# A change to a kernel

A Trainium2 kernel in raw Bass. Each change is traced through the code before it is run; then its result is given, and at the end why.

## The inputs

The reference program's inputs, by name, type and shape:

~~~text
x: float32 [16, 100, 256]
ctx_1024: float32 [16, 361, 256]
L0_xattn_Wq: float32 [256, 256]
L0_xattn_bq: float32 [256]
L0_xattn_Wk: float32 [256, 256]
L0_xattn_bk: float32 [256]
L0_xattn_Wv: float32 [256, 256]
L0_xattn_bv: float32 [256]
L0_xattn_Wo: float32 [256, 256]
L0_xattn_bo: float32 [256]
L0_ffn_gate_w: float32 [32, 256]
L0_ffn_gate_bias: float32 [32]
L0_ffn_w_gate: float32 [32, 128, 256]
L0_ffn_w_up: float32 [32, 128, 256]
L0_ffn_w_down: float32 [32, 256, 128]
L0_ffn_sh_gate: float32 [256, 256]
L0_ffn_sh_up: float32 [256, 256]
L0_ffn_sh_down: float32 [256, 256]
~~~

## The kernel

This version passes the check below. Parts that the changes do not touch are left out, as marked.

~~~python
import math
from contextlib import ExitStack
import concourse.bass as bass
from concourse import mybir
ALU = mybir.AluOpType
ACT = mybir.ActivationFunctionType
AX = mybir.AxisListType
F32 = mybir.dt.float32
F32R = mybir.dt.float32r
BF16 = mybir.dt.bfloat16
I32 = mybir.dt.int32
U32 = mybir.dt.uint32
P = 128
D = 256
KC = D // P
NB = 16
S = 100
NG = 4
BG = NB // NG
TG = BG * S
T = NB * S
NH = 16
DH = D // NH
RG = 4
NE = 32
NX = NE + 2
FI = 128
NGRP = 8
EPG = NE // NGRP
TOPG = 4
TOPK = 8
EPS = 1e-5
ROUTE_SCALE = 2.5
CST = P + TG + BG
MASKED = -1e30
TAKEN = -3e38
NOWHERE = -2e38
WEIGHT_ORDER = (1, 2, 0)
ID = D
WT = D + 1
ROW = D + 1 + NE
CAP = T + P
DUMMY = NE * CAP
SINK = T
TILES = 132
RING = 12
ROUNDS = TILES // RING
LEVELS = T // P + 1
XR = 8
YR = 4
NSUM = 3
NS = 2 * NG
NS1 = 4
NP = NB // 2
def block_kernel(nc, x, ctx_t, w_attn, w_gate_t, col_bias, row_bias, gate_bias, w_exp, consts, out_t):
    slots = nc.dram_tensor("slots", (DUMMY + P, ROW), F32).ap()
    sums = [nc.dram_tensor(f"sums{i}", (SINK + P, D), F32).ap() for i in range(NSUM)]
    with ExitStack() as top:
        sem = lambda name: top.enter_context(nc.semaphore(name))
        ps = top.enter_context(nc.psum_tensor("ps", [P, 8, 512], F32))
        used = [0]
        def tile(stack, name, shape, dt=F32):
            used[0] += -(-math.prod(shape[1:]) * (2 if dt is BF16 else 4) // 32) * 32
            return stack.enter_context(nc.sbuf_tensor(name, shape, dt))
        keep = lambda name, shape, dt=F32: tile(top, name, shape, dt)
        x_all = keep("x_all", [S, NB, D])
        h_all = keep("h_all", [P, KC, T])
        cst = keep("cst", [P, CST])
        gb = keep("gb", [S, NE])
# ... lines 70 to 80 left out
        thresholds = keep("thresholds", [NE, LEVELS])
        th = keep("th", [S, 2, 2 * NE])
        rt = keep("rt", [S, 6, 2 * NE])
        pair_max = keep("pair_max", [S, 2 * NGRP, 2])
# ... lines 85 to 103 left out
        tmp = lambda name, shape, dt=F32: part.enter_context(nc.sbuf_tensor(name, shape, dt))
# ... lines 105 to 116 left out
        xr = keep("xr", [S, XR, ROW])
        part = ExitStack()
        before = used[0]
# ... lines 120 to 122 left out
        wo = tmp("wo", [P, KC, D])
# ... lines 124 to 126 left out
        wg = tmp("wg", [P, KC, NE])
# ... lines 128 to 133 left out
        ot = tmp("ot", [P, KC, S])
# ... lines 135 to 141 left out
        before = used[0]
# ... lines 143 to 150 left out
        tmp = lambda name, shape, dt=F32: part.enter_context(nc.sbuf_tensor(name, shape, dt))
# ... lines 152 to 161 left out
        w_all = part.enter_context(nc.sbuf_tensor("w_all", [P, NE, 3 * D], F32))
        part.close()
        fin = top.enter_context(nc.sbuf_tensor("fin", [S, NG, NSUM, BG, D], F32))
        y_out = top.enter_context(nc.sbuf_tensor("y_out", [P, NG, KC, TG], F32))
# ... lines 166 to 180 left out
        pv_psum = sem("pv_psum"); rden_ready = sem("rden_ready"); ot_ready = sem("ot_ready")
        proj_psum = sem("proj_psum"); x1_ready = sem("x1_ready")
        st2_done = sem("st2_done"); mv2_done = sem("mv2_done"); var2_ready = sem("var2_ready"); shift_ready = sem("shift_ready")
        rstd2_ready = sem("rstd2_ready"); id_ready = sem("id_ready"); h1_ready = sem("h1_ready")
        ht_psum = sem("ht_psum"); ht_ready = sem("ht_ready")
# ... lines 186 to 188 left out
        rows_out = [sem(f"rows_out{i}") for i in range(XR)]
# ... lines 190 to 205 left out
        batch_cols = lambda B: slice(B * S, (B + 1) * S)
        of_group = lambda ap, g: ap[0:T, :].rearrange("(s b) d -> s b d", b=NB)[:, g * BG:(g + 1) * BG, :]
        def loaded(eng, ap, least, most):
            return nc.values_load_multi_w_load_instructions(
                ap, engines=[eng.engine], min_val=least, max_val=most, bass_reorder=False,
                skip_runtime_bounds_check_because="counts of rows and the clamped table cannot leave the bounds")[1]
        @block.sync
        def _(sp):
            def rows_load(g):
                sp.dma_start(x_all[:, g * BG:(g + 1) * BG, :], x[:, g * BG:(g + 1) * BG, :]).then_inc(x_in[g], 16)
            def context_load(g):
                sp.dma_start(ctx_f[:], ctx_t[:, :, group_cols(g)]).then_inc(ctx_in, 16)
            def experts_load(first, end):
                sp.dma_start(w_all[:, first:end, :], w_exp[2 + first:2 + end].rearrange("e p n -> p e n")).then_inc(expert_in, 16)
# ... lines 220 to 228 left out
            context_load(1)
            sp.dma_start(wg[:], w_gate_t).then_inc(gate_in, 16)
            sp.dma_start(gb[:], gate_bias.rearrange("(o e) -> o e", o=1).to_broadcast([S, NE])).then_inc(gate_in, 16)
            sp.dma_start(wo[:], w_attn[:, 3, :, :]).then_inc(weight_in[3], 16)
            rows_load(2)
            rows_load(3)
# ... lines 235 to 248 left out
            for g, (first, end) in enumerate(((6, 11), (11, 17), (17, 23), (23, 30))):
                sp.wait_ge(pv_psum, BG * (g + 1))
                experts_load(first, end)
                sp.wait_ge(x1_ready, BG * (g + 1))
                sp.dma_start(of_group(sums[0], g), x_all[:, g * BG:(g + 1) * BG, :]).then_inc(x1_out, 16)
            sp.wait_ge(pad_ready, 1)
            for at in loaded(sp, pad_at[0:1, 0:NE // 2], 0, DUMMY):
                sp.dma_start(slots[bass.ds(at, P), :], pad[:]).then_inc(pads_out, 16)
            for b in range(XR):
                sp.wait_ge(rows_out[b], 16 * TOPK * (NB // XR))
            sp.wait_ge(pads_out, 16 * NE)
            sp.wait_ge(pad_out0, 16)
            sp.wait_ge(table_ready, 2)
            def tile_loads(q):
                at = loaded(sp, tab[0:1, 1, bass.ds(q * RING, RING)], 0, DUMMY)
                for s in range(RING):
                    if not isinstance(q, int):
                        sp.wait_ge(added[s % NSUM], 16 * ((q - 1) * (RING // NSUM) + s // NSUM + 1))
                    sp.dma_start(tin[:, s, :], slots[bass.ds(at[s], P), :]).then_inc(row_in[s], 16)
# ... lines 268 to 281 left out
        def _(pool):
# ... lines 283 to 288 left out
            for g in range(NG):
# ... lines 290 to 294 left out
                pool.wait_ge(xn_ready, BG * (g + 1))
                rows = x_all[:, g * BG:(g + 1) * BG, :]
                pool.tensor_tensor(rows, rows, rb_vo[:, 1, :].unsqueeze(1).to_broadcast([S, BG, D]), ALU.add).then_inc(xb_ready, 1)
            pool.memset(pad[:], 0.0).then_inc(zero_pad, 1)
            pool.wait_ge(zero_pad, 1)
            pool.iota(pad[:, ID:ID + 1].bitcast(I32), [[1, 1]], base=SINK, channel_multiplier=1).then_inc(tables_ready, 1)
            pool.memset(ones_b[:], 1.0).then_inc(tables_ready, 1)
            pool.memset(ones_f[:], 1.0).then_inc(tables_ready, 1)
            pool.memset(run[:], 0.0).then_inc(tables_ready, 1)
            pool.iota(ebase[:], [[0, 2], [CAP, NE]], base=1, channel_multiplier=0,
                      allow_small_or_imprecise_dtypes=True).then_inc(tables_ready, 1)
            pool.iota(jota[:], [[1, TILES]], base=0, channel_multiplier=0, allow_small_or_imprecise_dtypes=True).then_inc(tables_ready, 1)
            pool.iota(thresholds[:], [[P, LEVELS]], base=0, channel_multiplier=0,
                      allow_small_or_imprecise_dtypes=True).then_inc(tables_ready, 1)
            def row_numbers(B):
                if B >= XR:
                    pool.wait_ge(rows_out[B % XR], 16 * TOPK * (B // XR))
                pool.iota(xr[:, B % XR, ID:ID + 1].bitcast(I32), [[1, 1]], base=B, channel_multiplier=NB).then_inc(id_ready, 1)
                pool.wait_ge(var2_ready, B + 1)
                pool.tensor_tensor(rstd2[:, B % 4:B % 4 + 1], ve2[:, B % 4:B % 4 + 1], minus_half[:, 0:1], ALU.pow).then_inc(rstd2_ready, 1)
            def rows_to_experts(B):
                pool.wait_ge(dest_ready, B // 2 + 1)
                for r in range(TOPK):
                    pool.indirect_dma_start(slots[:], bass.IndirectOffsetOnAxis(ap=dest[:, B % XR, r:r + 1], axis=0),
                                            xr[:, B % XR, :], None).then_inc(rows_out[B % XR], 16)
            pool.wait_ge(xt_lo_ready, NG)
            pool.wait_ge(v_psum, 2 * NG)
            pool.wait_ge(q_psum, KC * NG)
            for B in range(NB):
                row_numbers(B)
                if B >= 5:
                    rows_to_experts(B - 5)
            for B in range(NB - 5, NB):
                rows_to_experts(B)
            pool.wait_ge(zero_out, 16 * (2 * NSUM - 1))
            pool.wait_ge(x1_out, 16 * NG)
            for j in range(TILES):
                pool.wait_ge(yt_ready, j + 1)
                if j >= NSUM:
                    pool.wait_ge(added[j % NSUM], 16 * (j // NSUM))
                pool.indirect_dma_start(sums[j % NSUM][:], bass.IndirectOffsetOnAxis(ap=tin[:, j % RING, ID:ID + 1].bitcast(U32), axis=0),
                                        ysb[:, j % YR, :], None, compute_op=ALU.add, bounds_check=SINK - 1,
                                        oob_is_err=False).then_inc(added[j % NSUM], 16)
        @block.scalar
        def _(a):
            def context(g):
                a.wait_ge(ctx_in, 16 * (g + 1))
                a.activation(ctx_hi[:], ctx_f[:], ACT.Copy).then_inc(ctx_hi_ready, 1)
# ... lines 343 to 367 left out
            def exps(B, r):
                a.wait_ge(diff_ready, RG * B + r + 1)
                a.activation(prob[:, B % 2, r, :], prob[:, B % 2, r, :], ACT.Exp, scale=DH ** -0.5).then_inc(prob_ready, 1)
            def turned_out(B, r):
                a.wait_ge(pt_psum, RG * B + r + 1)
                if r == 0 and B:
                    a.wait_ge(pv_psum, B)
                a.activation(pt[:, r, :], ps[0:S, 4 + r % 2, 0:TG], ACT.Copy).then_inc(pt_ready, 1)
            def second_norm(B):
                a.wait_ge(shift_ready, B + 1)
                a.wait_ge(id_ready, B + 1)
                a.activation(xr[:, B % XR, 0:D], x_all[:, B, :], ACT.Identity, bias=nmr2[:, B % 4:B % 4 + 1],
                             scale=rstd2[:, B % 4:B % 4 + 1]).then_inc(h1_ready, 1)
            def rows_turned(B):
                a.wait_ge(ht_psum, B + 1)
                a.activation(h_all[:, :, batch_cols(B)], ps[:, 7, D:D + KC * S].rearrange("p (k q) -> p k q", k=KC),
                             ACT.Copy).then_inc(ht_ready, 1)
            def tanh_of_logits(B, bank, col):
                a.wait_ge(logit_psum, B + 1)
                if B >= 4 and B % 2 == 0:
                    a.wait_ge(weights_ready, B // 2 - 1)
                a.activation(th[:, B // 2 % 2, B % 2 * NE:(B % 2 + 1) * NE], ps[0:S, bank, col:col + NE], ACT.Tanh,
                             scale=0.5).then_inc(tanh_ready, 1)
            for i in range(NB):
                exps(i, 0)
                exps(i, 1)
                if i >= 4:
                    a.wait_ge(pt_psum, RG * i + 1)
                    tanh_of_logits(i - 4, 4, TG)
                turned_out(i, 0)
                exps(i, 2)
                turned_out(i, 1)
                exps(i, 3)
                turned_out(i, 2)
                turned_out(i, 3)
                if i >= 2:
                    second_norm(i - 2)
                if i >= 3:
                    rows_turned(i - 3)
            def shared_tanh(n):
                a.wait_ge(sg_psum, n + 1)
                if n >= 2:
                    a.wait_ge(sy_psum, n - 1)
                a.activation(sh_act[:, n % 2, :], ps[:, 4 * (n % 2), 0:TG], ACT.Tanh, scale=0.5).then_inc(sg_tanh, 1)
            tanh_of_logits(12, 4, TG)
            second_norm(14)
            rows_turned(13)
            shared_tanh(0)
            second_norm(15)
            tanh_of_logits(13, 4, TG)
            rows_turned(14)
            shared_tanh(1)
            tanh_of_logits(14, 7, D + KC * S)
            rows_turned(15)
            tanh_of_logits(15, 7, D + KC * S)
            for n in range(2, NS1):
                shared_tanh(n)
            a.wait_ge(pad_ready, 1)
            for at in loaded(a, pad_at[0:1, NE // 2:NE], 0, DUMMY):
                a.dma_start(slots[bass.ds(at, P), :], pad[:]).then_inc(pads_out, 16)
            def gate(q, s):
                j = q * RING + s
                a.wait_ge(gu_psum, j + 1)
                a.activation(opened_t[:, s % 2, :], ps[:, 2 + s % 2, 0:FI], ACT.Tanh, scale=0.5).then_inc(tanh_e, 1)
            def act_turned(j, s):
                a.wait_ge(at_psum, j + 1)
                if not (isinstance(j, int) and j < 2):
                    a.wait_ge(yt_psum, j - 1)
                a.activation(ats[:, s % 2, :], ps[:, 4 + s % 2, 0:P], ACT.Copy).then_inc(at_ready, 1)
            def rows_done(j, q, s):
                a.wait_ge(yt_psum, j + 1)
                if not (isinstance(j, int) and j < YR):
                    back = s - YR
                    a.wait_ge(added[back % NSUM], 16 * (q * (RING // NSUM) + back // NSUM + 1))
                a.activation(ysb[:, s % YR, :], ps[:, 6 + s % 2, 0:D], ACT.Copy).then_inc(yt_ready, 1)
            def turn(q, s):
                j = q * RING + s
                first = isinstance(q, int) and q == 0
                gate(q, s)
                if not (first and s < 1):
                    act_turned(j - 1, s - 1)
                if not (first and s < 2):
                    rows_done(j - 2, q if s >= 2 else q - 1, (s - 2) % RING)
            for s in range(RING):
# ... lines 452 to 461 left out
        def _(v):
            def group_stats(g):
                v.wait_ge(x_in[g], 16)
                for j in range(BG):
                    v.bn_stats(st[:, j, :], x_all[:, g * BG + j, :]).then_inc(st_done, 1)
                v.wait_ge(st_done, BG * (g + 1))
                for j in range(BG):
                    v.bn_aggr(mv[:, j, :], st[:, j, :]).then_inc(mv_done, 1)
                v.wait_ge(mv_done, BG * (g + 1))
                v.tensor_scalar(ve[:], mv[:, :, 1], EPS, None, ALU.add).then_inc(var_ready, 1)
            def normalise_group(g):
                v.wait_ge(rstd_ready, g + 1)
                for j in range(BG):
                    v.tensor_scalar(xn[:, j, :], x_all[:, g * BG + j, :], mv[:, j, 0:1], rstd[:, j:j + 1],
                                    ALU.subtract, ALU.mult).then_inc(xn_ready, 1)
            def projections(g):
# ... lines 478 to 482 left out
                for m in range(KC):
                    v.wait_ge(k_even_ready, KC * g + m + 1)
                    v.tensor_scalar(k_g[g][:, m, 1, :], ps[:, m, 0:TG], cb_qk[:, 1, m:m + 1], parity[:, 1:2],
                                    ALU.add, ALU.mult).then_inc(k_odd_ready, 1)
                if more:
                    normalise_group(g + 1)
                for j in range(BG):
# ... lines 490 to 492 left out
                    v.tensor_tensor(v_g[g][:, j, :].rearrange("p (n a d) -> p n a d", a=4, d=DH)[:, :, 0::3, :],
                                    by_head(ps[0:S, 4 + j // 2, (j % 2) * D:(j % 2 + 1) * D]), by_head(rb_vo[:, 0, :]),
                                    ALU.add).then_inc(v_ready, 1)
            group_stats(0)
            normalise_group(0)
            v.wait_ge(const_in, 16)
            v.tensor_reduce(parity[:], ident.rearrange("p (r t d) -> p t r d", t=2, d=DH), AX.XY, ALU.add).then_inc(parity_ready, 1)
            for i, matrix in enumerate(WEIGHT_ORDER):
                v.wait_ge(w_hi_ready, i + 1)
# ... lines 502 to 508 left out
            v.tensor_scalar(upper_b[:], mask_f[0:S, 0:S], 0.0, None, ALU.is_lt).then_inc(masks_ready, 1)
            v.scalar_tensor_tensor(upto[:], mask_f[0:NE, 0:NE], 0.0, ident[0:NE, 0:NE], ALU.is_lt, ALU.add).then_inc(masks_ready, 1)
            def maximum(B):
                v.wait_ge(score_psum, B + 1)
                for i in range(2):
                    v.tensor_reduce(nm[:, 8 * i:8 * i + 8].rearrange("p (r n) -> p r n", r=2),
                                    ps[0:S, 2 * i:2 * i + 2, 0:TG].rearrange("p r (n k) -> p r n k", k=S), AX.X, ALU.max,
                                    negate=True).then_inc(max_ready, 1)
            def differences(B):
                if B >= 2:
                    v.wait_ge(pt_psum, RG * (B - 1))
                for r in range(RG):
                    v.wait_ge(max_ready, 2 * B + r // 2 + 1)
                    v.tensor_tensor(prob[:, B % 2, r, :].rearrange("p (n k) -> p n k", k=S),
                                    ps[0:S, r, 0:TG].rearrange("p (n k) -> p n k", k=S),
                                    nm[:, 4 * r:4 * r + 4].unsqueeze(2).to_broadcast([S, 4, S]), ALU.add).then_inc(diff_ready, 1)
            def residual(B):
                v.wait_ge(xb_ready, B // BG + 1)
                v.wait_ge(proj_psum, B + 1)
                if B >= 2:
                    v.wait_ge(ht_ready, B - 1)
                v.tensor_tensor(x_all[:, B, :], ps[0:S, 7, 0:D], x_all[:, B, :], ALU.add).then_inc(x1_ready, 1)
                v.wait_ge(x1_ready, B + 1)
                v.bn_stats(st2[:], x_all[:, B, :]).then_inc(st2_done, 1)
                v.wait_ge(st2_done, B + 1)
                if B >= 4:
                    v.wait_ge(h1_ready, B - 3)
                v.bn_aggr(mv2[:, B % 4, :], st2[:]).then_inc(mv2_done, 1)
                v.wait_ge(mv2_done, B + 1)
                v.tensor_scalar(ve2[:, B % 4:B % 4 + 1], mv2[:, B % 4, 1:2], EPS, None, ALU.add).then_inc(var2_ready, 1)
            def shift(B):
                v.wait_ge(rstd2_ready, B + 1)
                v.scalar_tensor_tensor(nmr2[:, B % 4:B % 4 + 1], mv2[:, B % 4, 0:1], -1.0, rstd2[:, B % 4:B % 4 + 1], ALU.mult,
                                       ALU.mult).then_inc(shift_ready, 1)
            def outputs_scaled(B):
                v.wait_ge(pv_psum, B + 1)
                v.reciprocal(rden[:], ps[:, 6, KC * S:2 * KC * S].rearrange("p (m q) -> p m q", m=KC)).then_inc(rden_ready, 1)
                v.wait_ge(rden_ready, B + 1)
                v.tensor_tensor(ot[:], ps[:, 6, 0:KC * S].rearrange("p (m q) -> p m q", m=KC), rden[:], ALU.mult).then_inc(ot_ready, 1)
            done = [0]
            def then(*instructions):
                for i in instructions:
                    i.then_inc(step, 1)
                done[0] += len(instructions)
                v.wait_ge(step, done[0])
            def route(p):
                R = lambda i: rt[:, i, :]
                by_batch = lambda ap: ap.rearrange("p (b e) -> p b e", e=NE)
                by_group = lambda ap: ap.rearrange("p (n e) -> p n e", e=EPG)
                v.wait_ge(tanh_ready, 2 * p + 2)
                if p == 0:
                    v.wait_ge(gate_in, 32)
                then(v.tensor_scalar(R(1), th[:, p % 2, :], 0.5, 0.5, ALU.mult, ALU.add))
                then(v.tensor_tensor(by_batch(R(2)), by_batch(R(1)), gb[:].unsqueeze(1).to_broadcast([S, 2, NE]), ALU.add))
                pairs = R(2).rearrange("p (n t) -> p n t", t=2)
                then(v.tensor_tensor(pair_max[:].rearrange("p n t -> p (n t)"), pairs[:, :, 0], pairs[:, :, 1], ALU.max),
                     v.tensor_tensor(pair_min[:].rearrange("p n t -> p (n t)"), pairs[:, :, 0], pairs[:, :, 1], ALU.min))
                then(v.tensor_tensor(gs[:, 0, :], pair_max[:, :, 0], pair_max[:, :, 1], ALU.max),
                     v.tensor_tensor(gs[:, 1, :], pair_max[:, :, 0], pair_max[:, :, 1], ALU.min),
                     v.tensor_tensor(gs[:, 2, :], pair_min[:, :, 0], pair_min[:, :, 1], ALU.max))
                then(v.tensor_tensor(gs[:, 1, :], gs[:, 1, :], gs[:, 2, :], ALU.max))
                then(v.tensor_tensor(gs[:, 0, :], gs[:, 0, :], gs[:, 1, :], ALU.add))
                groups_of = lambda i, b: gs[:, i, b * NGRP:(b + 1) * NGRP]
                then(*[v.max(best[:, b, :], groups_of(0, b)) for b in range(2)])
                then(v.tensor_scalar(best[:, :, TOPG:], best[:, :, TOPG:], NOWHERE, None, ALU.min))
                then(*[v.match_replace(groups_of(2, b), best[:, b, :], groups_of(0, b), TAKEN) for b in range(2)])
                then(v.scalar_tensor_tensor(by_group(R(3)), gs[:, 2, :].unsqueeze(2).to_broadcast([S, 2 * NGRP, EPG]), TAKEN,
                                            by_group(R(2)), ALU.is_equal, ALU.mult))
                of_batch = lambda i, b: rt[:, i, b * NE:(b + 1) * NE]
                then(*[v.max(best_e[:, b, :], of_batch(3, b)) for b in range(2)])
                then(*[v.match_replace(of_batch(4, b), best_e[:, b, :], of_batch(3, b), TAKEN) for b in range(2)])
                v.tensor_scalar(mask_m[:].rearrange("p b e -> p (b e)"), R(4), TAKEN, None, ALU.is_equal).then_inc(mask_ready, 1)
                then(v.scalar_tensor_tensor(R(3), R(4), TAKEN, R(1), ALU.is_equal, ALU.mult))
                then(v.tensor_reduce(wsum[:, 0, :], by_batch(R(3)), AX.X, ALU.add))
                then(v.tensor_scalar(wsum[:, 1, :], wsum[:, 0, :], 1e-20, None, ALU.add))
                then(v.reciprocal(wsum[:, 0, :], wsum[:, 1, :]))
                v.wait_ge(h1_ready, 2 * p + 2)
                slot = 2 * p % XR
                v.scalar_tensor_tensor(xr[:, slot:slot + 2, WT:], by_batch(R(3)), ROUTE_SCALE / 2,
                                       wsum[:, 0, :].unsqueeze(2).to_broadcast([S, 2, NE]), ALU.mult, ALU.mult).then_inc(weights_ready, 1)
            def positions_read(p):
                if p == 0:
                    v.wait_ge(tables_ready, 7)
                v.wait_ge(pos_psum, p + 1)
                by_batch = lambda ap: ap.rearrange("p (b e) -> p b e", e=NE)
                v.tensor_tensor(by_batch(rt[:, 5, :]), by_batch(ps[0:S, 6, TG:TG + 2 * NE]), ebase[:], ALU.add).then_inc(pos_ready, 1)
            def destinations(p):
                slot = 2 * p % XR
                v.wait_ge(pos_ready, p + 1)
                then(v.scalar_tensor_tensor(rt[:, 0, :], rt[:, 4, :], TAKEN, rt[:, 5, :], ALU.is_equal, ALU.mult))
                then(*[v.max(best_d[:, b, :], rt[:, 0, b * NE:(b + 1) * NE]) for b in range(2)])
                v.wait_ge(weights_ready, p + 1)
                v.tensor_scalar(dest[:, slot:slot + 2, :], best_d[:], -1.0, None, ALU.add).then_inc(dest_ready, 1)
                if p + 1 < NP:
                    then(v.tensor_tensor(run_mid[:], mask_m[:, 0, :], mask_m[:, 1, :], ALU.add))
                    v.tensor_tensor(run[:], run[:], run_mid[:], ALU.add).then_inc(run_ready, 1)
            for i in range(NB):
                maximum(i)
                differences(i)
                if i >= 2:
                    residual(i - 2)
                if i >= 6 and i % 2 == 0:
                    route(i // 2 - 3)
                if i >= 2:
                    shift(i - 2)
                if i >= 1:
                    v.wait_ge(pv_psum, i)
                    if i >= 7 and i % 2 == 1:
                        positions_read((i - 7) // 2)
                    outputs_scaled(i - 1)
                if i >= 7 and i % 2 == 1:
                    destinations((i - 7) // 2)
            def shared_gate(n):
                s = n % 2
                v.wait_ge(sg_tanh, n + 1)
                v.scalar_tensor_tensor(sh_act[:, s, :], sh_act[:, s, :], 1.0, ps[:, 4 * s, 0:TG], ALU.add, ALU.mult).then_inc(sg_open, 1)
                v.wait_ge(sg_open, n + 1)
                v.scalar_tensor_tensor(sh_act[:, s, :], sh_act[:, s, :], 0.5, ps[:, 4 * s + 1, 0:TG], ALU.mult, ALU.mult).then_inc(sg_act, 1)
            def shared_out(c):
                v.wait_ge(sy_psum, 2 * c + 2)
                v.tensor_copy(y_sh[:, :, group_cols(c)], ps[:, 2:2 + KC, 0:TG]).then_inc(sy_ready, 1)
            residual(14)
            outputs_scaled(15)
            shift(14)
            route(5)
            residual(15)
            shift(15)
            shared_gate(0)
            positions_read(5)
            destinations(5)
            route(6)
            shared_gate(1)
            positions_read(6)
            destinations(6)
            route(7)
            positions_read(7)
            destinations(7)
            v.wait_ge(count_psum, 1)
            v.scalar_tensor_tensor(pad_at[:], ps[0:1, 6, 0:NE], -1.0, ebase[0:1, 0, :], ALU.add, ALU.add).then_inc(pad_ready, 1)
            then(v.tensor_tensor(over[:], ps[0:NE, 6, 64:64 + LEVELS], thresholds[:], ALU.is_gt))
            then(v.tensor_reduce(tiles_e[:], over[:], AX.X, ALU.add))
            v.tensor_scalar(shift_e[:], tiles_e[:], -float(P), float(CAP), ALU.mult, ALU.add).then_inc(tiles_ready, 1)
            shared_gate(2)
            v.wait_ge(begun_psum, 1)
            v.tensor_tensor(begun[:], jota[:], ps[0:NE, 6, 0:TILES], ALU.is_ge).then_inc(begun_ready, 1)
            shared_out(0)
            v.wait_ge(table_psum, 1)
            v.tensor_scalar(tab[:, 0, :], ps[0:1, 6, 0:TILES], float(NE - 1), None, ALU.min).then_inc(table_ready, 1)
            then(v.scalar_tensor_tensor(tab_mid[:], jota[0:1, :], float(P), ps[0:1, 6, TILES:2 * TILES], ALU.mult, ALU.add))
            v.tensor_scalar(tab[:, 1, :], tab_mid[:], float(DUMMY), None, ALU.min).then_inc(table_ready, 1)
            shared_gate(3)
            shared_out(1)
            def rows_turned(j, s):
                v.wait_ge(lt_psum, j + 1)
                if not (isinstance(j, int) and j < 2):
                    v.wait_ge(gu_psum, j - 1)
                v.tensor_copy(hts[:, s % 2], ps[:, s % 2, 0:KC * P].rearrange("p (k t) -> p k t", k=KC)).then_inc(lt_ready, 1)
            def gate(j, s, e):
                v.wait_ge(tanh_e, j + 1)
                v.scalar_tensor_tensor(opened_t[:, 2 + s % 2, :], opened_t[:, s % 2, :], 1.0, ps[:, 2 + s % 2, 0:FI], ALU.add,
                                       ALU.mult).then_inc(opened, 1)
                v.wait_ge(opened, j + 1)
                if not (isinstance(j, int) and j < 2):
                    v.wait_ge(at_psum, j - 1)
                v.scalar_tensor_tensor(act_t[:, s % 2, :], opened_t[:, 2 + s % 2, :], tin[:, s, bass.ds(e + WT, 1)],
                                       ps[:, 2 + s % 2, FI:2 * FI], ALU.mult, ALU.mult).then_inc(gated, 1)
            def round_of(q, last):
                e = loaded(v, tab[0:1, 0, bass.ds(q * RING, RING)], 0, NE - 1)
                for s in range(RING):
                    if not (last and s + 2 >= RING):
                        rows_turned(q * RING + s + 2, s)
                    gate(q * RING + s, s, e[s])
# ... lines 681 to 693 left out
            def sum_added(a, g):
                v.wait_ge(fin_in[a][g], 16)
                if a == 1:
                    v.wait_ge(fin_in[0][g], 16)
                else:
                    v.wait_ge(fin_sum[a - 1], g + 1)
                v.tensor_tensor(fin[:, g, 0], fin[:, g, 0], fin[:, g, a], ALU.add).then_inc(fin_sum[a], 1)
            for a in range(1, NSUM - 1):
                for g in range(NG):
                    sum_added(a, g)
            sum_added(NSUM - 1, 0)
            for g in range(NG):
# ... lines 706 to 710 left out
                for m in range(KC):
                    v.tensor_tensor(y_out[:, g, m, :], ps[:, 2 * g + m, 0:TG], y_sh[:, m, group_cols(g)], ALU.add).then_inc(y_ready, 1)
        @block.tensor
        def _(t):
            def product(out, pairs):
                n = 3 * len(pairs)
                i = 0
                for w_h, w_l, m_h, m_l in pairs:
                    for w, m in ((w_h, m_h), (w_h, m_l), (w_l, m_h)):
                        last = t.matmul(out, w, m, start=(i == 0), stop=(i == n - 1))
                        i += 1
                return last
# ... lines 723 to 758 left out
            def scores(B):
                if B:
                    t.wait_ge(diff_ready, RG * B)
                for r in range(RG):
                    t.matmul(ps[0:S, r, 0:TG], ident_b[:], mask_b[:], start=True, stop=False, skip_group_check=True)
                cols = batch_cols(B % BG)
                for m in range(KC):
                    for r in range(RG):
                        rows = slice(32 * r, 32 * r + 32)
                        last = t.matmul(ps[0:S, r, 2 * m * S:2 * (m + 1) * S], q_g[B // BG][rows, m, cols],
                                        k_g[B // BG][rows, m, :, cols], start=False, stop=True, skip_group_check=True)
                last.then_inc(score_psum, 1)
            def logits(B, bank, col):
                t.wait_ge(ht_ready, B + 1)
                for k in range(KC):
                    last = t.matmul(ps[0:S, bank, col:col + NE], h_all[:, k, batch_cols(B)], wg[:, k, :], start=(k == 0),
                                    stop=(k == KC - 1), skip_group_check=True)
                last.then_inc(logit_psum, 1)
            def turn(B, r):
                n = RG * B + r
                t.wait_ge(prob_ready, n + 1)
                if n >= 2:
                    t.wait_ge(pt_ready, n - 1)
                if r == 0 and B >= 4:
                    logits(B - 4, 4, TG)
                if r == 2 and B >= 4:
                    t.wait_ge(tanh_ready, B - 3)
                for j in range(4):
                    last = t.transpose(ps[0:S, 4 + r % 2, j * S:(j + 1) * S], prob[:, B % 2, r, j * S:(j + 1) * S], ident[0:S, 0:S])
                last.then_inc(pt_psum, 1)
            def positions(p):
                t.wait_ge(mask_ready, p + 1)
                if p:
                    t.wait_ge(run_ready, p)
                else:
                    t.wait_ge(tables_ready, 7)
                    t.wait_ge(masks_ready, 2)
                cols = lambda b, n: ps[0:S, 6, TG + b * NE:TG + (b + n) * NE]
                t.matmul(cols(0, 2), upper_b[:], mask_m[:].rearrange("p b e -> p (b e)"), start=True, stop=False, skip_group_check=True)
                for b in range(2):
                    t.matmul(cols(b, 1), ones_b[:, 0:S], run[:], start=False, stop=(b == 0), skip_group_check=True)
                return t.matmul(cols(1, 1), ones_b[:, 0:S], mask_m[:, 0, :], start=False, stop=True, skip_group_check=True)
            def values(B):
                t.wait_ge(pt_ready, RG * (B + 1))
                if B:
                    t.wait_ge(ot_ready, B)
                for m in range(KC):
                    for p in range(2):
                        for r in range(RG):
                            h = 8 * m + 2 * r + p
                            t.matmul(ps[32 * r:32 * r + 32, 6, m * S:(m + 1) * S], v_g[B // BG][:, B % BG, 32 * h:32 * h + 32],
                                     pt[:, r, (2 * m + p) * S:(2 * m + p + 1) * S], start=(p == 0), stop=(p == 1),
                                     skip_group_check=True)
                if B >= 6 and B % 2 == 0:
                    positions(B // 2 - 3).then_inc(pos_psum, 1)
                for p in range(2):
                    for r in range(RG):
                        last = t.matmul(ps[32 * r:32 * r + 32, 6, KC * S:2 * KC * S], ones_pad[:, p, :],
                                        pt[:, r, :].rearrange("k (m p q) -> k m p q", m=KC, p=2)[:, :, p, :],
                                        start=(p == 0), stop=(p == 1), skip_group_check=True)
                last.then_inc(pv_psum, 1)
            def project(B):
                t.wait_ge(ot_ready, B + 1)
                if B:
                    t.wait_ge(x1_ready, B)
                for k in range(KC):
                    last = t.matmul(ps[0:S, 7, 0:D], ot[:, k, :], wo[:, k, :], start=(k == 0), stop=(k == KC - 1),
                                    skip_group_check=True)
                last.then_inc(proj_psum, 1)
            def turn_rows(B):
                t.wait_ge(h1_ready, B + 1)
                if B >= 14:
                    t.wait_ge(x1_ready, NB)
                    t.wait_ge(ht_ready, B)
                for k in range(KC):
                    last = t.transpose(ps[:, 7, D + k * S:D + (k + 1) * S], xr[:, B % XR, k * P:(k + 1) * P], ident[0:S, 0:S])
                last.then_inc(ht_psum, 1)
            t.wait_ge(const_cast, 2)
            t.wait_ge(weight_in[3], 16)
            t.wait_ge(gate_in, 32)
            t.wait_ge(k_odd_ready, KC * NG)
            t.wait_ge(v_ready, NB)
            t.wait_ge(q_ready, KC * NG)
            t.wait_ge(pads_ready, 4 + NG)
            scores(0)
            for i in range(NB):
                turn(i, 0)
                turn(i, 1)
                if i + 1 < NB:
                    scores(i + 1)
                turn(i, 2)
                turn(i, 3)
                if i:
                    project(i - 1)
                if i >= 3:
                    turn_rows(i - 3)
                values(i)
            def shared_gate_up(n):
                c, e = n // 2, n % 2
                if n == 0:
                    t.wait_ge(shared_in, 16)
                    t.wait_ge(diff_ready, RG * NB)
                if n == 1:
                    t.wait_ge(pt_ready, RG * NB)
                    t.wait_ge(tanh_ready, 14)
                if n >= 2:
                    t.wait_ge(sg_act, n - 1)
                t.wait_ge(ht_ready, BG * (c + 1))
                for part_of in range(2):
                    for k in range(KC):
                        last = t.matmul(ps[:, 4 * (n % 2) + part_of, 0:TG], w_sh[:, e, (2 * part_of + k) * P:(2 * part_of + k + 1) * P],
                                        h_all[:, k, group_cols(c)], start=(k == 0), stop=(k == KC - 1))
                last.then_inc(sg_psum, 1)
            def shared_down(n):
                c, e = n // 2, n % 2
                t.wait_ge(sg_act, n + 1)
                if e == 0 and c:
                    t.wait_ge(sy_ready, c)
                for m in range(KC):
                    last = t.matmul(ps[:, 2 + m, 0:TG], w_sh[:, e, 2 * D + m * P:2 * D + (m + 1) * P], sh_act[:, n % 2, :],
                                    start=(e == 0), stop=(e == 1), skip_group_check=True)
                last.then_inc(sy_psum, 1)
            logits(12, 4, TG)
            project(15)
            turn_rows(13)
            shared_gate_up(0)
            t.wait_ge(tanh_ready, 13)
            logits(13, 4, TG)
            t.wait_ge(ot_ready, NB)
            positions(5).then_inc(pos_psum, 1)
            turn_rows(14)
            shared_gate_up(1)
            logits(14, 7, D + KC * S)
            t.wait_ge(tanh_ready, 15)
            turn_rows(15)
            shared_down(0)
            logits(15, 7, D + KC * S)
            t.wait_ge(dest_ready, 6)
            positions(6).then_inc(pos_psum, 1)
            shared_gate_up(2)
            shared_down(1)
            t.wait_ge(dest_ready, 7)
            positions(7).then_inc(pos_psum, 1)
            t.wait_ge(dest_ready, 8)
            for i, m in enumerate((run[:], mask_m[:, 0, :], mask_m[:, 1, :])):
                t.matmul(ps[0:1, 6, 0:NE], ones_b[:, 0:1], m, start=(i == 0), stop=(i == 2), skip_group_check=True)
            for i, m in enumerate((run[:], mask_m[:, 0, :], mask_m[:, 1, :])):
                last = t.matmul(ps[0:NE, 6, 64:64 + LEVELS], m, ones_b[:, 0:LEVELS], start=(i == 0), stop=(i == 2), skip_group_check=True)
# ... lines 907 to 920 left out
            def turn_tile(q, s, j):
                if not (isinstance(j, int) and j < 2):
                    t.wait_ge(lt_ready, j - 1)
                t.wait_ge(row_in[s], 16 * (q + 1))
                for k in range(KC):
                    last = t.transpose(ps[:, s % 2, k * P:(k + 1) * P], tin[:, s, k * P:(k + 1) * P], ident)
                last.then_inc(lt_psum, 1)
            def gate_up(j, s, e):
                t.wait_ge(lt_ready, j + 1)
                if not (isinstance(j, int) and j < 2):
                    t.wait_ge(gated, j - 1)
                w = w_all[:, bass.ds(e, 1), 0:2 * D].rearrange("p o (t k n) -> p k (o t) n", t=2, k=KC)
                for k in range(KC):
                    last = t.matmul(ps[:, 2 + s % 2, 0:2 * FI].rearrange("p (t n) -> p t n", t=2), hts[:, s % 2, k, :], w[:, k],
                                    start=(k == 0), stop=(k == KC - 1))
                last.then_inc(gu_psum, 1)
            def turn_act(j, s):
                t.wait_ge(gated, j + 1)
                if not (isinstance(j, int) and j < 2):
                    t.wait_ge(at_ready, j - 1)
                t.transpose(ps[:, 4 + s % 2, 0:P], act_t[:, s % 2, :], ident).then_inc(at_psum, 1)
            def down(j, s, e):
                t.wait_ge(at_ready, j + 1)
                if not (isinstance(j, int) and j < 2):
                    t.wait_ge(yt_ready, j - 1)
                t.matmul(ps[:, 6 + s % 2, 0:D], ats[:, s % 2, :], w_all[:, bass.ds(e, 1), 2 * D:].rearrange("p o n -> p (o n)"),
                         start=True, stop=True).then_inc(yt_psum, 1)
# ... lines 948 to 997 left out
def constants():
    import numpy as np
    cst = np.zeros((P, CST), np.float32)
    cst[:, 0:P] = np.eye(P)
    causal = np.where(np.arange(S)[None, :] <= np.arange(S)[:, None], 0.0, MASKED)
    cst[0:S, P:P + TG] = np.tile(causal, (1, 4))
    cst[:, -BG:] = -0.5
    return cst
def kernel(x, ctx_1024, L0_xattn_Wq, L0_xattn_bq, L0_xattn_Wk, L0_xattn_bk, L0_xattn_Wv, L0_xattn_bv, L0_xattn_Wo,
# ... lines 1007 to 1011 left out
    A = np.asarray
# ... lines 1013 to 1031 left out
    args = [nc.dram_tensor(k, a.shape, mybir.dt.from_np(a.dtype), kind="ExternalInput").ap() for k, a in arrays.items()]
    out_t = nc.dram_tensor("out_t", (D, T), F32, kind="ExternalOutput").ap()
# ... lines 1034 to 1037 left out
~~~

## The check

Each version is built for the chip and then run in the instruction-level simulator with its race detector on. The run must end, and the outputs must be finite and agree with the reference within bounds. A version can fail by a data race, a semaphore race, a deadlock, NaN or inf, wrong values, a read of memory that it has not written, or a refusal by the build. The simulator fills memory that was never written with NaN and refuses most reads of bytes that still belong to an earlier tile. The race detector takes semaphore waits and drains, with what follows from them, as order. Queue order serves between TensorE's matmuls and transposes, except in the row-tile case below; on another engine it does not order a compute instruction's write after an earlier compute instruction's read, whatever the distance. It also counts as data races, when nothing orders them, two engines on one PSUM bank and 32-partition quadrant, reads included; two matmuls from different row tiles of one tiling mode into one bank and quadrant; and two Pool instructions in which different Q7 cores both read or both write the same 16 partitions, the cores being counted from each operand's start partition. A wait on an engine's compute instruction covers its earlier compute instructions. Most reads of SBUF or PSUM bytes last written under another tensor's name are refused, padding included.

## Change 1, to the kernel above

~~~diff
--- before.py
+++ after.py
@@ -32,6 +32,7 @@
 EPS = 1e-5
 ROUTE_SCALE = 2.5
 CST = P + TG + BG
+LOGITS = D + KC * S
 MASKED = -1e30
 TAKEN = -3e38
 NOWHERE = -2e38
@@ -46,7 +47,7 @@
 RING = 12
 ROUNDS = TILES // RING
 LEVELS = T // P + 1
-XR = 8
+XR = NB
 YR = 4
 NSUM = 3
 NS = 2 * NG
@@ -306,10 +307,7 @@
             pool.iota(jota[:], [[1, TILES]], base=0, channel_multiplier=0, allow_small_or_imprecise_dtypes=True).then_inc(tables_ready, 1)
             pool.iota(thresholds[:], [[P, LEVELS]], base=0, channel_multiplier=0,
                       allow_small_or_imprecise_dtypes=True).then_inc(tables_ready, 1)
-            def row_numbers(B):
-                if B >= XR:
-                    pool.wait_ge(rows_out[B % XR], 16 * TOPK * (B // XR))
-                pool.iota(xr[:, B % XR, ID:ID + 1].bitcast(I32), [[1, 1]], base=B, channel_multiplier=NB).then_inc(id_ready, 1)
+            def scale_of(B):
                 pool.wait_ge(var2_ready, B + 1)
                 pool.tensor_tensor(rstd2[:, B % 4:B % 4 + 1], ve2[:, B % 4:B % 4 + 1], minus_half[:, 0:1], ALU.pow).then_inc(rstd2_ready, 1)
             def rows_to_experts(B):
@@ -321,10 +319,12 @@
             pool.wait_ge(v_psum, 2 * NG)
             pool.wait_ge(q_psum, KC * NG)
             for B in range(NB):
-                row_numbers(B)
-                if B >= 5:
-                    rows_to_experts(B - 5)
-            for B in range(NB - 5, NB):
+                pool.iota(xr[:, B, ID:ID + 1].bitcast(I32), [[1, 1]], base=B, channel_multiplier=NB).then_inc(id_ready, 1)
+            for B in range(NB):
+                scale_of(B)
+                if B >= 3:
+                    rows_to_experts(B - 3)
+            for B in range(NB - 3, NB):
                 rows_to_experts(B)
             pool.wait_ge(zero_out, 16 * (2 * NSUM - 1))
             pool.wait_ge(x1_out, 16 * NG)
@@ -382,18 +382,19 @@
                 a.wait_ge(ht_psum, B + 1)
                 a.activation(h_all[:, :, batch_cols(B)], ps[:, 7, D:D + KC * S].rearrange("p (k q) -> p k q", k=KC),
                              ACT.Copy).then_inc(ht_ready, 1)
-            def tanh_of_logits(B, bank, col):
+            def tanh_of_logits(B):
                 a.wait_ge(logit_psum, B + 1)
                 if B >= 4 and B % 2 == 0:
                     a.wait_ge(weights_ready, B // 2 - 1)
-                a.activation(th[:, B // 2 % 2, B % 2 * NE:(B % 2 + 1) * NE], ps[0:S, bank, col:col + NE], ACT.Tanh,
+                a.activation(th[:, B // 2 % 2, B % 2 * NE:(B % 2 + 1) * NE], ps[0:S, 7, LOGITS:LOGITS + NE], ACT.Tanh,
                              scale=0.5).then_inc(tanh_ready, 1)
             for i in range(NB):
                 exps(i, 0)
                 exps(i, 1)
-                if i >= 4:
-                    a.wait_ge(pt_psum, RG * i + 1)
-                    tanh_of_logits(i - 4, 4, TG)
+                if i >= 3:
+                    tanh_of_logits(i - 3)
+                if i >= 2:
+                    second_norm(i - 2)
                 turned_out(i, 0)
                 exps(i, 2)
                 turned_out(i, 1)
@@ -401,25 +402,21 @@
                 turned_out(i, 2)
                 turned_out(i, 3)
                 if i >= 2:
-                    second_norm(i - 2)
-                if i >= 3:
-                    rows_turned(i - 3)
+                    rows_turned(i - 2)
             def shared_tanh(n):
                 a.wait_ge(sg_psum, n + 1)
                 if n >= 2:
                     a.wait_ge(sy_psum, n - 1)
                 a.activation(sh_act[:, n % 2, :], ps[:, 4 * (n % 2), 0:TG], ACT.Tanh, scale=0.5).then_inc(sg_tanh, 1)
-            tanh_of_logits(12, 4, TG)
+            tanh_of_logits(13)
             second_norm(14)
-            rows_turned(13)
+            rows_turned(14)
             shared_tanh(0)
             second_norm(15)
-            tanh_of_logits(13, 4, TG)
-            rows_turned(14)
+            tanh_of_logits(14)
+            rows_turned(15)
             shared_tanh(1)
-            tanh_of_logits(14, 7, D + KC * S)
-            rows_turned(15)
-            tanh_of_logits(15, 7, D + KC * S)
+            tanh_of_logits(15)
             for n in range(2, NS1):
                 shared_tanh(n)
             a.wait_ge(pad_ready, 1)
@@ -525,8 +522,6 @@
             def residual(B):
                 v.wait_ge(xb_ready, B // BG + 1)
                 v.wait_ge(proj_psum, B + 1)
-                if B >= 2:
-                    v.wait_ge(ht_ready, B - 1)
                 v.tensor_tensor(x_all[:, B, :], ps[0:S, 7, 0:D], x_all[:, B, :], ALU.add).then_inc(x1_ready, 1)
                 v.wait_ge(x1_ready, B + 1)
                 v.bn_stats(st2[:], x_all[:, B, :]).then_inc(st2_done, 1)
@@ -606,18 +601,16 @@
                 maximum(i)
                 differences(i)
                 if i >= 2:
-                    residual(i - 2)
-                if i >= 6 and i % 2 == 0:
-                    route(i // 2 - 3)
-                if i >= 2:
                     shift(i - 2)
                 if i >= 1:
-                    v.wait_ge(pv_psum, i)
-                    if i >= 7 and i % 2 == 1:
-                        positions_read((i - 7) // 2)
                     outputs_scaled(i - 1)
-                if i >= 7 and i % 2 == 1:
-                    destinations((i - 7) // 2)
+                if i >= 4 and i % 2 == 0:
+                    route(i // 2 - 2)
+                if i >= 1:
+                    residual(i - 1)
+                if i >= 4 and i % 2 == 0:
+                    positions_read(i // 2 - 2)
+                    destinations(i // 2 - 2)
             def shared_gate(n):
                 s = n % 2
                 v.wait_ge(sg_tanh, n + 1)
@@ -627,19 +620,15 @@
             def shared_out(c):
                 v.wait_ge(sy_psum, 2 * c + 2)
                 v.tensor_copy(y_sh[:, :, group_cols(c)], ps[:, 2:2 + KC, 0:TG]).then_inc(sy_ready, 1)
-            residual(14)
+            shift(14)
             outputs_scaled(15)
-            shift(14)
-            route(5)
+            route(6)
             residual(15)
             shift(15)
             shared_gate(0)
-            positions_read(5)
-            destinations(5)
-            route(6)
-            shared_gate(1)
             positions_read(6)
             destinations(6)
+            shared_gate(1)
             route(7)
             positions_read(7)
             destinations(7)
@@ -768,10 +757,12 @@
                         last = t.matmul(ps[0:S, r, 2 * m * S:2 * (m + 1) * S], q_g[B // BG][rows, m, cols],
                                         k_g[B // BG][rows, m, :, cols], start=False, stop=True, skip_group_check=True)
                 last.then_inc(score_psum, 1)
-            def logits(B, bank, col):
+            def logits(B):
                 t.wait_ge(ht_ready, B + 1)
+                if B:
+                    t.wait_ge(tanh_ready, B)
                 for k in range(KC):
-                    last = t.matmul(ps[0:S, bank, col:col + NE], h_all[:, k, batch_cols(B)], wg[:, k, :], start=(k == 0),
+                    last = t.matmul(ps[0:S, 7, LOGITS:LOGITS + NE], h_all[:, k, batch_cols(B)], wg[:, k, :], start=(k == 0),
                                     stop=(k == KC - 1), skip_group_check=True)
                 last.then_inc(logit_psum, 1)
             def turn(B, r):
@@ -779,10 +770,6 @@
                 t.wait_ge(prob_ready, n + 1)
                 if n >= 2:
                     t.wait_ge(pt_ready, n - 1)
-                if r == 0 and B >= 4:
-                    logits(B - 4, 4, TG)
-                if r == 2 and B >= 4:
-                    t.wait_ge(tanh_ready, B - 3)
                 for j in range(4):
                     last = t.transpose(ps[0:S, 4 + r % 2, j * S:(j + 1) * S], prob[:, B % 2, r, j * S:(j + 1) * S], ident[0:S, 0:S])
                 last.then_inc(pt_psum, 1)
@@ -809,8 +796,6 @@
                             t.matmul(ps[32 * r:32 * r + 32, 6, m * S:(m + 1) * S], v_g[B // BG][:, B % BG, 32 * h:32 * h + 32],
                                      pt[:, r, (2 * m + p) * S:(2 * m + p + 1) * S], start=(p == 0), stop=(p == 1),
                                      skip_group_check=True)
-                if B >= 6 and B % 2 == 0:
-                    positions(B // 2 - 3).then_inc(pos_psum, 1)
                 for p in range(2):
                     for r in range(RG):
                         last = t.matmul(ps[32 * r:32 * r + 32, 6, KC * S:2 * KC * S], ones_pad[:, p, :],
@@ -827,8 +812,7 @@
                 last.then_inc(proj_psum, 1)
             def turn_rows(B):
                 t.wait_ge(h1_ready, B + 1)
-                if B >= 14:
-                    t.wait_ge(x1_ready, NB)
+                if B:
                     t.wait_ge(ht_ready, B)
                 for k in range(KC):
                     last = t.transpose(ps[:, 7, D + k * S:D + (k + 1) * S], xr[:, B % XR, k * P:(k + 1) * P], ident[0:S, 0:S])
@@ -846,13 +830,17 @@
                 turn(i, 1)
                 if i + 1 < NB:
                     scores(i + 1)
+                if i:
+                    project(i - 1)
                 turn(i, 2)
                 turn(i, 3)
-                if i:
-                    project(i - 1)
-                if i >= 3:
-                    turn_rows(i - 3)
+                if i >= 2:
+                    turn_rows(i - 2)
                 values(i)
+                if i >= 2:
+                    logits(i - 2)
+                if i >= 4 and i % 2 == 0:
+                    positions(i // 2 - 2).then_inc(pos_psum, 1)
             def shared_gate_up(n):
                 c, e = n // 2, n % 2
                 if n == 0:
@@ -860,7 +848,6 @@
                     t.wait_ge(diff_ready, RG * NB)
                 if n == 1:
                     t.wait_ge(pt_ready, RG * NB)
-                    t.wait_ge(tanh_ready, 14)
                 if n >= 2:
                     t.wait_ge(sg_act, n - 1)
                 t.wait_ge(ht_ready, BG * (c + 1))
@@ -878,26 +865,17 @@
                     last = t.matmul(ps[:, 2 + m, 0:TG], w_sh[:, e, 2 * D + m * P:2 * D + (m + 1) * P], sh_act[:, n % 2, :],
                                     start=(e == 0), stop=(e == 1), skip_group_check=True)
                 last.then_inc(sy_psum, 1)
-            logits(12, 4, TG)
             project(15)
-            turn_rows(13)
+            turn_rows(14)
             shared_gate_up(0)
-            t.wait_ge(tanh_ready, 13)
-            logits(13, 4, TG)
-            t.wait_ge(ot_ready, NB)
-            positions(5).then_inc(pos_psum, 1)
-            turn_rows(14)
+            logits(14)
+            positions(6).then_inc(pos_psum, 1)
             shared_gate_up(1)
-            logits(14, 7, D + KC * S)
-            t.wait_ge(tanh_ready, 15)
             turn_rows(15)
             shared_down(0)
-            logits(15, 7, D + KC * S)
-            t.wait_ge(dest_ready, 6)
-            positions(6).then_inc(pos_psum, 1)
+            logits(15)
             shared_gate_up(2)
             shared_down(1)
-            t.wait_ge(dest_ready, 7)
             positions(7).then_inc(pos_psum, 1)
             t.wait_ge(dest_ready, 8)
             for i, m in enumerate((run[:], mask_m[:, 0, :], mask_m[:, 1, :])):
~~~

### Trace

1. The diff, in order.
- Constants: `LOGITS = D + KC * S` = 456. `XR` goes from 8 to 16, so `xr` has 16 slots and `rows_out` 16 semaphores.
- Pool: `row_numbers` is split. All 16 iotas run first, the `rows_out` reuse wait goes, and `rows_to_experts` lags 3, not 5.
- ScalarE: `tanh_of_logits` reads bank 7 columns 456 to 487. `second_norm(i-2)` and `tanh(i-3)` sit before `turned_out(i,0)`, and `rows_turned(i-2)` ends the trip.
- VectorE: `residual` loses its `ht_ready` wait and runs as `residual(i-1)`. `route`, `positions_read` and `destinations` move to even trips.
- TensorE: `logits` moves from bank 4 to bank 7 with a `tanh_ready` wait. `project(i-1)` goes before `turn(i,2)`, `turn_rows(i-2)` after `turn(i,3)`, `logits(i-2)` and `positions(i//2-2)` after `values(i)`.
- The tail is reordered to match.

2. Sizes. Columns 456 to 487 lie inside bank 7's 512 and do not meet `project` (0 to 255) or `turn_rows` (256 to 455). `xr` grows by 8 × 289 × 4 = 9248 bytes per partition. The total cannot be formed, because many allocations, the scratch parts and `kernel` are partly left out. The same holds for the count of semaphores, which rises by 8.

3. Pool and `xr`. Could a slot be rewritten while its scatter reads it? With 16 slots, `B % XR` is B and each slot is used once, so the removed `rows_out` wait has nothing left to guard. The closing loop waits for `16 * TOPK * (NB // XR)` = 128 on each semaphore, and each receives 8 increments of 16. The iota writes only column `ID`, and `second_norm` still waits `id_ready` B+1. This closes.

4. Deadlock: does Pool block `scale_of`? On trip B=3 Pool issues `scale_of(3)`, then `rows_to_experts(0)` waits `dest_ready` 1, from `destinations(0)` in VectorE trip 4. That trip needs `shift(2)`, fed by `scale_of(2)`, already issued. `route(0)` needs `tanh_ready` 2, from `tanh(1)` in ScalarE trip 4, fed by `logits(1)` in TensorE trip 3. `positions(0)`, after `values(4)`, needs `mask_ready` 1 from that route. `project(3)` needs `ot_ready` 4, which `outputs_scaled(3)` gives before `route(0)`. Middle trip 8 repeats this: `route(2)` wants `tanh_ready` 6, from `tanh(5)` in ScalarE trip 8, and `logits(5)` is in TensorE trip 7. In the tail, `positions(6)` waits `mask_ready` 7 from `route(6)`, which needs `tanh(13)`, fed by `logits(13)` of trip 15. No cycle shows.

5. Bank 6: can `positions(p)` after `values(i)` collide with `outputs_scaled(i)`? `positions(p)` waits `mask_ready` from `route(p)`, after `outputs_scaled(i-1)` on VectorE. `positions_read(p)` waits `pos_psum` in trip i, before `outputs_scaled(i)` of trip i+1. `values(i+1)` waits `ot_ready` i+1, whose VectorE instruction comes after `positions_read(p)`. In the tail `positions(6)` waits `mask_ready` 7, after `outputs_scaled(15)`. The bank is ordered on these paths.

6. Bank 7: what did the removed wait do? In the old order, TensorE issued `project(B)` then `turn_rows(B-2)`, and `residual(B)` held `ht_ready` B-1. So VectorE's read of bank 7 came after the transposes and after ScalarE had read them. Now `turn_rows(B-1)` follows `project(B)` in the same trip, and that wait is gone.

7. Trip i=2, traced. TensorE issues `project(1)`, incrementing `proj_psum` to 2, then `turn(2,2)`, `turn(2,3)`, `turn_rows(0)`. VectorE does `differences(2)`, `shift(0)`, `outputs_scaled(1)`, `residual(1)`. `residual(1)` reads `ps[0:S, 7, 0:D]`; `turn_rows(0)` writes `ps[:, 7, D + k * S:...]`, same bank, quadrants 0 to 3.

8. Is the read before the write? `turn_rows(0)` waits `h1_ready` 1 only, and for B=0 skips the `ht_ready` wait. `h1_ready` 1 comes from `second_norm(0)`, which waits `shift_ready` 1, and `shift(0)` stands earlier than `residual(1)` on VectorE. `turn(2,3)` waits `prob_ready` 12, from exps after `diff_ready` 12, also earlier than `residual(1)`, and `pt_ready` 10, a ScalarE copy. `project(1)` itself waited `ot_ready` 2 and `x1_ready` 1, again earlier. The next `x1_ready` 2 wait is in `project(2)`, a trip later. So nothing orders read before write.

9. Is the write before the read? `residual(1)` waits `xb_ready` 1 and `proj_psum` 2, the latter incremented before `turn_rows(0)`. Ahead of it in the queue, `outputs_scaled(1)` waits `pv_psum` 2, from `values(1)`. No `ht_psum` or `ht_ready` is reached. The pair is unordered both ways. Columns differ, but the Trainium skill's PSUM page says two engines on one bank and quadrant collide even at disjoint columns.

10. Later trips and other pairs. At i=8, `turn_rows(6)` waits `h1_ready` 7 and `ht_ready` 6, and `residual(7)` has neither `ht_ready` 7 nor `ht_psum`; the same gap. ScalarE's `rows_turned(i-2)` read against `residual(i-1)`'s read lacks an edge too. `project(i)` in trip i+1 also follows `turn(i+1,1)`, whose `exps(i+1,1)` precedes `tanh_of_logits(i-2)` on ScalarE, so a TensorE write may meet that tanh read; `x1_ready` and `ot_ready` do not cover it.

11. Weighing. The dropped `ht_ready` wait leaves bank 7 shared by three engines with no order, first at `residual(1)` against `turn_rows(0)`. The gap is in the wait graph, so a detector should report it whatever the timing. No earlier fault shows, except that a space or semaphore shortage cannot be excluded. The forecast is a data race by PSUM bank conflict.

Verdict before the run: it fails with a data race (chance of passing: 4 in 100).

### Result

The version failed with a data race.

~~~text
PsumBankConflict: PSUM bank conflict (core 0): DVE READ(ps) and the earlier PE WRITE(ps) both use PSUM bank 7, partitions 0-31, and nothing orders them: the earlier instruction is PE instruction #374 and engine DVE is only synchronized with PE instructions through #364.
Prior Instruction I-4664 :  PE Matmult out=[dt.float32@ps_set+3940:[[4096, 128], [1, 100]]] in=[dt.float32@cst_set:[[532, 100], [1, 100]], dt.float32@xr_set+128:[[4624, 100], [1, 128]]] start_tensor_calc=True stop_tensor_calc=True is_transpose=True tile_size=(128, 128) tile_position=(0, 0)  update:S[ht_psum]++1
Current Instruction I-2661 : DVE TensorTensor wait:S[proj_psum]>=2 out=[dt.float32@x_all_set+256:[[4096, 100], [1, 256]]] in=[dt.float32@ps_set+3584:[[4096, 100], [1, 256]], dt.float32@x_all_set+256:[[4096, 100], [1, 256]]] op=AluOpType.add  update:S[x1_ready]++1
~~~

## Trying a fix

Steps 7 to 9 found it: I-4664 is `turn_rows(0)`, PE #374; I-2661 is `residual(1)`, synchronized only through #364. Restoring the VectorE wait would deadlock, so `turn_rows` must wait `x1_ready`. Step 10's tanh gap needs `tanh_ready` in `project`; `turn_rows(15)` after `logits(14)` repeats it.

~~~diff
--- before.py
+++ after.py
@@ -807,4 +807,6 @@
                 if B:
                     t.wait_ge(x1_ready, B)
+                if B >= 2:
+                    t.wait_ge(tanh_ready, B - 1)
                 for k in range(KC):
                     last = t.matmul(ps[0:S, 7, 0:D], ot[:, k, :], wo[:, k, :], start=(k == 0), stop=(k == KC - 1),
@@ -813,6 +815,8 @@
             def turn_rows(B):
                 t.wait_ge(h1_ready, B + 1)
+                t.wait_ge(x1_ready, min(B + 2, NB))
                 if B:
                     t.wait_ge(ht_ready, B)
+                    t.wait_ge(tanh_ready, B)
                 for k in range(KC):
                     last = t.transpose(ps[:, 7, D + k * S:D + (k + 1) * S], xr[:, B % XR, k * P:(k + 1) * P], ident[0:S, 0:S])
~~~

`residual(B+1)` now precedes `turn_rows(B)`, hence also `rows_turned(B)` and `logits(B)`. `project(B)` follows `tanh(B-2)`, and `proj_psum` carries that to VectorE; `turn_rows(15)` follows `tanh(14)`. No cycle appears: `residual(B+1)` needs only the earlier `project(B+1)` and logits of the trip before, and `min` caps the last count at 16. Space and semaphores passed the build. The remaining risk is a fault in the moved code that the first one hid. Chance of passing: 86 in 100.

The patched version passed the check.

The run confirms that the added waits order bank 7; the patched version was not run on a chip. It cures the fault, giving up the overlap of `residual(B+1)` with `turn_rows(B)`. No hunk was tested alone. "Restoring the VectorE wait would deadlock" is false: the old wait closes no cycle; it covers just `turn_rows(B-2)`, which now precedes `project(B)`, so it would leave the reported pair open. "needs only" also omits `rstd2_ready`, `pv_psum` and `xb_ready`. `tanh_ready` in `turn_rows` is new order just at B = 15.

## Why change 1 failed

Before the change, `turn_rows(B-1)` came after `project(B+1)`, whose `x1_ready` B+1 wait put it behind `residual(B)`. The change moved it ahead of that wait.

The deciding rule, two engines on one bank and quadrant, is on the Trainium skill's PSUM page, which measured `PSUM_COLLISION` even at disjoint columns, and mostly wrong data in colliding reads, so a chip run can go wrong whenever the two overlap in time.

The trace in hindsight. The forecast was right; steps 7 to 9 decided it with the reported pair. Step 1, "`route`, `positions_read` and `destinations` move to even trips": `route` was already on even trips, from 6, now from 4. Step 1, "`logits` moves from bank 4 to bank 7": calls 14 and 15 were already in bank 7. Step 11, "shared by three engines with no order": partial order remains, since `rows_turned` waits `ht_psum` and `tanh_of_logits` waits `logit_psum`. Step 11 also blames "The dropped `ht_ready` wait" for `residual(1)` against `turn_rows(0)`: the old wait stood under `if B >= 2` and covered only `turn_rows(B-2)`, so the earlier place of `turn_rows` opened that pair.

Step 10's gap of `project` against tanh is real in the code, though no run reported it. The step missed the same gap in the tail, `turn_rows(15)` against the tanh read of batch 14, where the change had dropped a `tanh_ready` 15 wait. The patched version closes both. Step 2's space and semaphore doubt rested on left-out lines; the build went through.

To carry over. When a change drops a wait on a PSUM read or moves another matmul or transpose up behind the producer, check that waits order the read against every access by another engine to that bank and quadrant, reads included, even at disjoint columns.
